# A change to a kernel

A Trainium2 kernel in raw Bass. Each change is traced through the code before it is run; then its result is given, and at the end why.

## The inputs

From the reference program:

~~~python
kernel_name = 'mk_adj_resnorm_d2_adj_768_4b7732'
~~~

The reference program's inputs, by name, type and shape:

~~~text
x: float32 [128, 64, 768]
adj: bool [128, 64, 64]
L0_gnn_W: float32 [12, 768, 64]
L0_gnn_b: float32 [64]
L0_gnn_w_src: float32 [12, 64, 1]
L0_gnn_w_dst: float32 [12, 64, 1]
L0_gnn_H_w: float32 [768, 768]
L0_gnn_H_b: float32 [768]
L1_gnn_Wq: float32 [768, 768]
L1_gnn_bq: float32 [768]
L1_gnn_Wk: float32 [768, 768]
L1_gnn_bk: float32 [768]
L1_gnn_Wv: float32 [768, 768]
L1_gnn_bv: float32 [768]
L1_gnn_Wf: float32 [768, 768]
L1_gnn_bf: float32 [768]
~~~

## The kernel

This version passes the check below. Parts that the changes do not touch are left out, as marked.

~~~python
from contextlib import ExitStack
import concourse.bass as bass
from concourse import mybir
F32 = mybir.dt.float32
F32R = mybir.dt.float32r
U8 = mybir.dt.uint8
I32 = mybir.dt.int32
ALU = mybir.AluOpType
ACT = mybir.ActivationFunctionType
AX_X = mybir.AxisListType.X
P = 128
NODES = 64
D = 768
KC = D // P
HALF = D // 2
HEADS0, E0 = 12, 64
HEADS1, E1 = 6, 128
SCALE1 = float(1.0 / (E1 ** 0.5))
LEAKY = 0.2
MASKED0 = -999.0
MASKED1 = -9000000000000000.0
EPS = 1e-5
RSQRT_SEED = float(0x5F3759DF)
LAYER0_UNROLL = 4
LAYER1_UNROLL = 2
GT = 2
GN = GT * P
def banks(ps):
    return ps[:, :, 0:HALF]
def halves(sb):
    return sb.rearrange("p (b n) -> p b n", b=2)
def per_head(sb, heads):
    return sb.rearrange("p (a m) -> p a m", a=heads)
def over(col, heads, n):
    return col.unsqueeze(2).to_broadcast([col.shape[0], heads, n])
def rsqrt_steps(dve, var, y, q, seed, eps, done):
    r = seed.bitcast(F32)
    done(dve.tensor_scalar(var, var, eps, None, ALU.add))
    done(dve.tensor_single_scalar(seed, var.bitcast(I32), 1, ALU.arith_shift_right))
    done(dve.tensor_scalar(y.bitcast(I32), seed, -1.0, RSQRT_SEED, ALU.mult, ALU.add))
    for _ in range(2):
        done(dve.tensor_scalar(q, y, y, var, ALU.mult, ALU.mult))
        done(dve.tensor_scalar(r, q, 0.375, -1.25, ALU.mult, ALU.add))
        done(dve.tensor_scalar(r, r, q, 1.875, ALU.mult, ALU.add))
        done(dve.tensor_scalar(y, y, r, None, ALU.mult))
RSQRT_STEPS = 11
def split_weights(nc, block, sources, stage, w_hi, w_lo, sem):
    units = [(m, c) for m in range(len(sources)) for c in range(KC)]
    slots = stage.shape[1]
# ... lines 50 to 52 left out
    def load(sp):
        for n, (m, c) in enumerate(units):
            if n >= slots:
                sp.wait_ge(lo_done, n - slots + 1)
            sp.dma_start(stage[:, n % slots, :], sources[m][c * P:(c + 1) * P, :]).then_inc(loaded[n % slots], 16)
    def hi(act):
        for n, (m, c) in enumerate(units):
            act.wait_ge(loaded[n % slots], 16 * (n // slots + 1))
            act.copy(w_hi[:, m, c, :], stage[:, n % slots, :]).then_inc(hi_done, 1)
    def lo(dve):
        for n, (m, c) in enumerate(units):
            dve.wait_ge(hi_done, n + 1)
            dve.tensor_tensor(w_lo[:, m, c, :], stage[:, n % slots, :], w_hi[:, m, c, :].bitcast(F32),
                              ALU.subtract).then_inc(lo_done, 1)
    return load, hi, lo, lo_done, len(units)
def product(pe, out, left, right):
    terms = [(c, a, b) for c in range(KC) for a, b in ((0, 0), (0, 1), (1, 0))]
    for n, (c, a, b) in enumerate(terms):
        ins = pe.matmul(out, left[a][c], right[b][c], start=(n == 0), stop=(n == len(terms) - 1))
    return ins
def identity(pool, ident, ones, sem_ones, sem_ident):
    pool.wait_ge(sem_ones, 1)
    pool.affine_select(out=ident, in_=ones, compare_op=ALU.is_equal, fill=0.0, base=0,
                       pattern=[[-1, P]], channel_multiplier=1).then_inc(sem_ident, 1)
def layer0(nc, x, adj, W, b, w_src, w_dst, Ht, H_b, x1):
    NT = x.shape[0] // P
# ... lines 79 to 81 left out
    with ExitStack() as ctx:
        def sb(name, shape, dt=F32):
            return ctx.enter_context(nc.sbuf_tensor("L0_" + name, shape, dt))
        def sem(name):
            return ctx.enter_context(nc.semaphore("L0_" + name))
# ... lines 87 to 101 left out
        logits = sb("logits", [P, D])
# ... lines 103 to 106 left out
        probsT = sb("probsT", [P, HEADS0, P])
# ... lines 108 to 126 left out
        def psum(name):
            return ctx.enter_context(nc.psum_tensor("L0_" + name, [P, 2, 512], F32))
# ... lines 129 to 131 left out
        ps_pt = psum("ps_pt")
        x_in = [sem(f"x_in{s}") for s in range(4)]
        x1_stored = [sem(f"x1_stored{s}") for s in range(2)]
        consts_in, memsets, ident_ok, graph_ok, bd_zero = (
            sem(n) for n in ("consts_in", "memsets", "ident_ok", "graph_ok", "bd_zero"))
# ... lines 137 to 153 left out
        def steps(eng, step, last):
            U = LAYER0_UNROLL
            for T in range(U):
                step(T, T, lambda d: 0 <= T + d < NT)
            with eng.Fori(1, NT // U - 1) as i:
                for u in range(U):
                    step(i * U + u, u, lambda d: True)
            for T in range(NT - U, last):
                step(T, T % U, lambda d: 0 <= T + d < NT)
        def x_use(T, u):
            return (T - u) * 8 + 32
        def x1_use(T, u):
            return (T - 4 - u % 2) * 8 + 16
        def copy_block(act, parity, g):
            rows = slice(parity * NODES, (parity + 1) * NODES)
            s = slice(g * NODES, (g + 1) * NODES)
            out = probsT[s, :, s].rearrange("p (b c two) n -> p b c two n", b=2, two=2)[:, :, :, parity, :]
            src_ = banks(ps_pt)[rows, :, :].rearrange("p b (c n) -> p b c n", c=KC // 2)[:, :, :, s]
            return act.copy(out, src_)
        @block.sync
        def _(sp):
            for t in range(4):
                sp.dma_start(x_tok[:, t, :], x_t[t]).then_inc(x_in[t], 16)
                sp.dma_start(adj_u8[:, t, :], adj_t[t]).then_inc(x_in[t], 16)
            w_load(sp)
            for out, row in ((b_less1, b), (wsrc_all, w_src), (wdst_all, w_dst), (Hb_all, H_b)):
                sp.dma_start(out[:, :], row.partition_broadcast(P)).then_inc(consts_in, 16)
            def step(T, u, has):
                if has(4):
                    sp.wait_ge(delta_done, T + 1)
                    sp.wait_ge(x2_done, T + 1)
                    sp.dma_start(x_tok[:, u, :], x_t[T + 4]).then_inc(x_in[u], 16)
                    sp.dma_start(adj_u8[:, u, :], adj_t[T + 4]).then_inc(x_in[u], 16)
                if has(-1):
                    sp.wait_ge(norm_done, T)
                    sp.dma_start(x1_t[T - 1], x1_out[:, (u + 1) % 2, :]).then_inc(x1_stored[(u + 1) % 2], 16)
            steps(sp, step, NT + 1)
            for s in range(2):
                sp.wait_ge(x1_stored[s], 16 * (NT // 2))
        @block.gpsimd
        def _(pool):
            pool.memset(ones[:, :], 1.0).then_inc(memsets, 1)
            identity(pool, ident[:, :], ones[:, :], memsets, ident_ok)
            pool.wait_ge(graph_ok, 6)
            pool.wait_ge(consts_in, 64)
            pool.tensor_scalar(b_less1[:, :], b_less1[:, :], -1.0, None, ALU.add).then_inc(memsets, 1)
            pool.wait_ge(memsets, 2)
            def step(T, u, has):
                if has(-2):
                    pool.wait_ge(att_done, T - 1)
                    pool.tensor_tensor(per_head(att[:, :], HEADS0), per_head(att[:, :], HEADS0),
                                       b_less1[:, :].unsqueeze(1).to_broadcast([P, HEADS0, E0]),
                                       ALU.add).then_inc(attb_done, 1)
                if has(0):
                    pool.wait_ge(tanh_done, T + 1)
                    if has(-1):
                        pool.wait_ge(src_done, T)
                    pool.tensor_tensor(th_src[:, :], th[:, :], wsrc_all[:, :], ALU.mult).then_inc(thsrc_done, 1)
                    pool.wait_ge(dst_done, T + 1)
                    if has(-1):
                        pool.wait_ge(bc_done, T)
                    pool.tensor_tensor(
                        per_head(dst_diag[:, :], HEADS0), over(dst[:, :], HEADS0, NODES),
                        node_of[:, :].unsqueeze(1).to_broadcast([P, HEADS0, NODES]), ALU.mult).then_inc(diag_done, 1)
                if has(-2):
                    pool.wait_ge(elu_sum, T - 1)
                    pool.tensor_tensor(feat[:, :], feat[:, :], x_tok[:, (u - 2) % 4, :],
                                       ALU.subtract).then_inc(delta_done, 1)
                    pool.wait_ge(delta_done, T - 1)
                    pool.wait_ge(gate_done, 2 * (T - 1))
                    pool.tensor_tensor(feat[:, :], feat[:, :], gate[:, u % 2, :], ALU.mult).then_inc(gated_done, 1)
                    pool.wait_ge(gated_done, T - 1)
                    pool.wait_ge(x2_done, T - 1)
                    pool.tensor_tensor(x1_out[:, u % 2, :], x1_out[:, u % 2, :], feat[:, :], ALU.add).then_inc(y_done, 1)
            steps(pool, step, NT + 2)
        @block.scalar
        def _(act):
            act.wait_ge(bd_zero, 1)
            def transposed_hi(u):
                act.copy(xT_hi[:, u % 2, :, :].rearrange("p (b c) n -> p b (c n)", b=2),
                         banks(ps_xa)).then_inc(hi_done, 1)
# ... lines 235 to 237 left out
            def exps(T, u, heads):
                for a in heads:
                    act.activation(per_head(probs[:, :], HEADS0)[:, a, :], per_head(logits[:, :], HEADS0)[:, a, :],
                                   ACT.Exp, bias=neg_max[:, a:a + 1],
                                   accum_out=row_sum[:, (u - 1) % 2, a:a + 1]).then_inc(exp_done, 1)
            def step(T, u, has):
# ... lines 244 to 261 left out
                if has(0):
# ... lines 263 to 268 left out
                    act.activation(not_adj[:, u % 2, :], adj_u8[:, u, :], ACT.Copy, scale=-1.0,
                                   bias=1.0).then_inc(mask_done, 1)
                if has(-2):
                    act.wait_ge(attb_done, T - 1)
                    if has(-3):
                        act.wait_ge(y_done, T - 2)
                    act.activation(feat[:, :], att[:, :], ACT.Relu, scale=-1.0, bias=-1.0).then_inc(relu_done, 1)
                    act.wait_ge(relu_done, T - 1)
                    act.activation(feat[:, :], feat[:, :], ACT.Exp, scale=-1.0).then_inc(elu_done, 1)
# ... lines 278 to 287 left out
                if has(-1):
# ... lines 289 to 291 left out
                    act.wait_ge(gate_done, 2 * T - 1)
                    act.activation(g, g, ACT.Copy, scale=0.5, bias=0.5).then_inc(gate_done, 1)
                if has(-3):
                    act.wait_ge(shift_done, T - 2)
                    out = x1_out[:, (u + 1) % 2, :]
                    act.activation(out, out, ACT.Identity, scale=rstd[:, 0:1],
                                   bias=shift[:, 0:1]).then_inc(norm_done, 1)
            steps(act, step, NT + 3)
        @block.vector
        def _(dve):
            def transposed_lo(u):
                dve.tensor_tensor(xT_lo[:, u % 2, :, :].rearrange("p (b c) n -> p b (c n)", b=2), banks(ps_xa),
                                  xT_hi[:, u % 2, :, :].bitcast(F32).rearrange("p (b c) n -> p b (c n)", b=2),
                                  ALU.subtract).then_inc(lo_done, 1)
            dve.memset(probsT[:, :, :], 0.0).then_inc(bd_zero, 1)
            dve.memset(same_graph[:, :], 0.0).then_inc(graph_ok, 1)
            dve.wait_ge(graph_ok, 1)
            for g in range(2):
                dve.memset(same_graph[g * NODES:(g + 1) * NODES, g * NODES:(g + 1) * NODES], 1.0).then_inc(graph_ok, 1)
            dve.memset(masked[:, :], MASKED0).then_inc(graph_ok, 1)
            dve.wait_ge(ident_ok, 1)
            for g in range(2):
                s = slice(g * NODES, (g + 1) * NODES)
                dve.tensor_copy(node_of[s, :], ident[s, s]).then_inc(graph_ok, 1)
            dve.wait_ge(bd_zero, 1)
            dve.wait_ge(hi_done, 1)
            transposed_lo(0)
            w_split_lo(dve)
            dve.wait_ge(consts_in, 64)
            dve.wait_ge(graph_ok, 4)
            def step(T, u, has):
                if has(-2):
# ... lines 324 to 327 left out
                    dve.tensor_tensor(
                        att[:, :].rearrange("p (b a e) -> p b a e", b=2, e=E0),
                        banks(ps_xa).rearrange("p b (a e) -> p b a e", e=E0),
                        row_inv[:, :].rearrange("p (b a) -> p b a", b=2).unsqueeze(3)
                        .to_broadcast([P, 2, HEADS0 // 2, E0]), ALU.mult).then_inc(att_done, 1)
                if has(-1):
                    dve.wait_ge(bc_done, T)
# ... lines 335 to 337 left out
                    dve.tensor_tensor(
                        logits[:, :].rearrange("p (b a m) -> p b a m", b=2, m=NODES),
                        banks(ps_pt).rearrange("p b (a m) -> p b a m", m=NODES),
                        src[:, (u - 1) % 2, :].rearrange("p (b a) -> p b a", b=2).unsqueeze(3)
                        .to_broadcast([P, 2, HEADS0 // 2, NODES]), ALU.add).then_inc(sum_done, 1)
                    dve.wait_ge(sum_done, T)
                    dve.scalar_tensor_tensor(out=logits[:, :], in0=logits[:, :], scalar=LEAKY, in1=logits[:, :],
                                             op0=ALU.mult, op1=ALU.max).then_inc(leaky_done, 1)
                    dve.wait_ge(graph_ok, 4)
                    dve.wait_ge(leaky_done, T)
                    dve.wait_ge(mask_done, T)
                    dve.copy_predicated(
                        per_head(logits[:, :], HEADS0),
                        not_adj[:, (u - 1) % 2, :].unsqueeze(1).to_broadcast([P, HEADS0, NODES]),
                        masked[:, 0:1].unsqueeze(2).to_broadcast([P, HEADS0, NODES])).then_inc(masked_done, 1)
                    dve.wait_ge(masked_done, T)
                    dve.tensor_reduce(neg_max[:, :], per_head(logits[:, :], HEADS0), AX_X, ALU.max,
                                      negate=True).then_inc(max_done, 1)
                if has(1):
                    dve.wait_ge(hi_done, T + 2)
                    transposed_lo(u + 1)
                if has(0):
                    dve.wait_ge(tanh_done, T + 1)
                    dve.tensor_tensor(th_dst[:, :], th[:, :], wdst_all[:, :], ALU.mult).then_inc(thdst_done, 1)
                    dve.wait_ge(thdst_done, T + 1)
                    if has(-1):
                        dve.wait_ge(diag_done, T)
                    dve.tensor_reduce(dst[:, :], per_head(th_dst[:, :], HEADS0), AX_X, ALU.add).then_inc(dst_done, 1)
                    dve.wait_ge(thsrc_done, T + 1)
                    dve.tensor_reduce(src[:, u % 2, :], per_head(th_src[:, :], HEADS0), AX_X,
                                      ALU.add).then_inc(src_done, 1)
                if has(-2):
                    dve.wait_ge(elu_done, T - 1)
                    dve.scalar_tensor_tensor(out=feat[:, :], in0=att[:, :], scalar=-1.0, in1=feat[:, :],
                                             op0=ALU.max, op1=ALU.add).then_inc(elu_sum, 1)
                if has(-3):
                    out = x1_out[:, (u + 1) % 2, :]
# ... lines 375 to 377 left out
                    ins.then_inc(stat_done, 1)
                    dve.wait_ge(consts_in, 64)
                    dve.wait_ge(stat_done, T - 2)
                    dve.bn_aggr(mean_var[:, :], stats[:, :, :]).then_inc(mv_done, 1)
# ... lines 382 to 385 left out
                    def done(ins):
                        n[0] += 1
                        ins.then_inc(newton, 1)
                        dve.wait_ge(newton, (T - 3) * RSQRT_STEPS + n[0])
                    rsqrt_steps(dve, mean_var[:, 1:2], rstd[:, :], tmp[:, :], seed[:, :], EPS, done)
                    assert n[0] == RSQRT_STEPS
                    dve.tensor_scalar(shift[:, :], mean_var[:, 0:1], rstd[:, 0:1], -1.0, ALU.mult,
                                      ALU.mult).then_inc(shift_done, 1)
                if has(0):
                    dve.wait_ge(g_done, T + 1)
                    if has(-2):
                        dve.wait_ge(gated_done, T - 1)
                    dve.tensor_tensor(halves(gate[:, u % 2, :]), banks(ps_g), halves(Hb_all[:, :]),
                                      ALU.add).then_inc(z_done, 1)
            steps(dve, step, NT + 3)
        @block.tensor
        def _(pe):
            pe.wait_ge(ident_ok, 1)
            pe.wait_ge(graph_ok, 3)
            def transpose_x(T, u):
                pe.wait_ge(x_in[u % 4], x_use(T, u % 4))
                for c in range(KC):
                    ins = pe.transpose(banks(ps_xa)[:, c // 3, (c % 3) * P:(c % 3 + 1) * P],
                                       x_tok[:, u % 4, c * P:(c + 1) * P], ident[:, :])
                ins.then_inc(xT_done, 1)
            def project(ps, matrix, half, u):
                cols = slice(half * HALF, (half + 1) * HALF)
                return product(pe, ps[:, half, 0:HALF],
                               [[xT[:, u % 2, c, :] for c in range(KC)] for xT in (xT_hi, xT_lo)],
                               [[w[:, matrix, c, cols] for c in range(KC)] for w in (w_hi, w_lo)])
            transpose_x(0, 0)
            pe.wait_ge(w_ready, w_units)
            def step(T, u, has):
                if has(0):
                    pe.wait_ge(lo_done, T + 1)
                    if has(-1):
                        pe.wait_ge(h_copied, T)
                    project(ps_h, 0, 0, u)
                if has(1):
                    if has(-2):
                        pe.wait_ge(att_done, T - 1)
                    transpose_x(T + 1, u + 1)
                if has(0):
                    project(ps_h, 0, 1, u).then_inc(h_done, 1)
                    if has(-1):
                        pe.wait_ge(z_done, T)
                    project(ps_g, 1, 0, u)
                if has(-1):
                    pe.wait_ge(exp_done, HEADS0 * T)
                    for c in range(KC):
                        ins = pe.transpose(banks(ps_pt)[:, c // 3, (c % 3) * P:(c % 3 + 1) * P],
                                           probs[:, c * P:(c + 1) * P], ident[:, :])
                    ins.then_inc(pt_done, 1)
                if has(0):
                    project(ps_g, 1, 1, u).then_inc(g_done, 1)
                if has(-1):
                    pe.wait_ge(ptc_done, T)
                if has(0):
                    pe.wait_ge(diag_done, T + 1)
                    for s in range(2):
                        ins = pe.matmul(ps_pt[:, s, 0:HALF], same_graph[:, :],
                                        dst_diag[:, s * HALF:(s + 1) * HALF], start=True, stop=True)
                    ins.then_inc(bc_done, 1)
                if has(-1):
                    if has(1):
                        pe.wait_ge(lo_done, T + 2)
                    for a in range(HEADS0):
                        half, at = a // 6, (a % 6) * E0
                        ins = pe.matmul(ps_xa[:, half, at:at + E0], probsT[:, a, :],
                                        h_tok[:, (u - 1) % 2, a * E0:(a + 1) * E0], start=True, stop=True)
                    ins.then_inc(pv_done, 1)
            steps(pe, step, NT + 1)
def layer1(nc, x1, adj, Wq, bq, Wk, bk, Wv, bv, Wf, bf, out):
    NG = x1.shape[0] // GN
    PAIRS = HEADS1 // 2
    PN = 2 * GT
    x1_g = x1.rearrange("(g t p) d -> g p t d", t=GT, p=P)
    out_g = out.rearrange("(g t p) d -> g p t d", t=GT, p=P)
    adj_g = adj.rearrange("(g t p) m -> g p t m", t=GT, p=P)
    with ExitStack() as ctx:
        def sb(name, shape, dt=F32):
            return ctx.enter_context(nc.sbuf_tensor("L1_" + name, shape, dt))
        def sem(name):
            return ctx.enter_context(nc.semaphore("L1_" + name))
        w_hi = sb("w_hi", [P, 4, KC, D], F32R)
        w_lo = sb("w_lo", [P, 4, KC, D], F32R)
        x_tok = sb("x_tok", [P, 2, GT, D])
        adj_u8 = sb("adj_u8", [P, 2, GT, NODES], U8)
        mask = sb("mask", [P, 2, GT, NODES])
        xT_hi = sb("xT_hi", [P, KC, GN], F32R)
        xT_lo = sb("xT_lo", [P, KC, GN], F32R)
        v_tok = sb("v_tok", [P, GT, D])
        qT = sb("qT", [P, 2, 2, GN])
        kT = sb("kT", [P, 2, GN])
        logits = sb("logits", [P, PN, NODES])
        neg_max = sb("neg_max", [P, PN])
        probs = sb("probs", [P, PN, NODES])
        row_sum = sb("row_sum", [P, PN])
        row_inv = sb("row_inv", [P, PN])
        probsT = sb("probsT", [P, PN, P])
        cT_hi = sb("cT_hi", [P, KC, GN], F32R)
        cT_lo = sb("cT_lo", [P, KC, GN], F32R)
        bq_col, bk_col, bv_col = (sb(n, [P, HEADS1]) for n in ("bq_col", "bk_col", "bv_col"))
        bf_all = sb("bf_all", [P, D])
        stats = sb("stats", [P, GT, 2, 6])
        mean_var = sb("mean_var", [P, GT, 2])
        rstd = sb("rstd", [P, GT])
        tmp = sb("tmp", [P, GT])
        seed = sb("seed", [P, GT], I32)
        ident = sb("ident", [P, P])
        ones = sb("ones", [P, P])
        def psum(name):
            return ctx.enter_context(nc.psum_tensor("L1_" + name, [P, 512], F32))
        ps_q, ps_k, ps_s, ps_pt, ps_c = (psum(n) for n in ("ps_q", "ps_k", "ps_s", "ps_pt", "ps_c"))
        ps_a = [psum(f"ps_a{i}") for i in range(3)]
        v_bank = [0, 1, 2, 0]
        o_bank = [1, 2, 0, 1]
        ps_x = [ps_q, ps_k, ps_s]
        x_in = [sem(f"x_in{s}") for s in range(2)]
        stored = [sem(f"stored{s}") for s in range(2)]
        consts_in, memsets, ident_ok, bd_zero = (sem(n) for n in ("consts_in", "memsets", "ident_ok", "bd_zero"))
        xT_done, hi_done, lo_done = sem("xT_done"), sem("xT_hi_done"), sem("xT_lo_done")
        v_done, v_copied, o_done, o_added = (sem(n) for n in ("v_done", "v_copied", "o_done", "o_added"))
        q_done, q_copied, k_done, k_copied, s_done = (
            sem(n) for n in ("q_done", "q_copied", "k_done", "k_copied", "s_done"))
        mask_done, logit_done, max_done, exp_done, inv_done, probs_done = (
            sem(n) for n in ("mask_done", "logit_done", "max_done", "exp_done", "inv_done", "probs_done"))
        pt_done, ptc_act, ptc_dve, c_done, c_hi, c_lo = (
            sem(n) for n in ("pt_done", "ptc_act", "ptc_dve", "c_done", "c_hi", "c_lo"))
        biased, stat_done, mv_done, newton, norm_done = (
            sem(n) for n in ("biased", "stat_done", "mv_done", "newton", "norm_done"))
        block = ctx.enter_context(nc.Block())
        w_load, w_split_hi, w_split_lo, w_ready, w_units = split_weights(
            nc, block, [Wq, Wk, Wv, Wf], x_tok.rearrange("p s t d -> p (s t) d"), w_hi, w_lo, sem)
        def groups(eng, body):
            U = LAYER1_UNROLL
            for G in range(U):
                body(G, G, G == 0, False)
            with eng.Fori(1, NG // U - 1) as i:
                for s in range(U):
                    body(i * U + s, s, False, False)
            for G in range(NG - U, NG):
                body(G, G % U, False, G == NG - 1)
        def x_use(G, s):
            return (G - s) * 16 + 32
        @block.sync
        def _(sp):
            w_load(sp)
            sp.dma_start(bf_all[:, :], bf.partition_broadcast(P)).then_inc(consts_in, 16)
            for col, bias in ((bq_col, bq), (bk_col, bk), (bv_col, bv)):
                sp.dma_start(col[:, :], bias).then_inc(consts_in, 16)
            sp.wait_ge(w_ready, w_units)
            for G in range(2):
                sp.dma_start(x_tok[:, G], x1_g[G]).then_inc(x_in[G], 16)
                sp.dma_start(adj_u8[:, G], adj_g[G]).then_inc(x_in[G], 16)
            def body(G, s, first, last):
                more = not isinstance(G, int) or G + 2 < NG
                sp.wait_ge(norm_done, GT * (G + 1))
                sp.dma_start(out_g[G], x_tok[:, s]).then_inc(stored[s], 16)
                if more:
                    sp.dma_start(adj_u8[:, s], adj_g[G + 2]).then_inc(x_in[s], 16)
                    sp.wait_ge(stored[s], (G - s) * 8 + 16)
                    sp.dma_start(x_tok[:, s], x1_g[G + 2]).then_inc(x_in[s], 16)
            groups(sp, body)
            for s in range(2):
                sp.wait_ge(stored[s], 16 * (NG // 2))
        @block.gpsimd
        def _(pool):
            pool.memset(ones[:, :], 1.0).then_inc(memsets, 1)
            identity(pool, ident[:, :], ones[:, :], memsets, ident_ok)
            pool.wait_ge(consts_in, 64)
            def body(G, s, first, last):
                pool.wait_ge(xT_done, 3 * (G + 1))
                for t in range(GT):
                    pool.tensor_tensor(x_tok[:, s, t], x_tok[:, s, t], bf_all[:, :], ALU.add).then_inc(biased, 1)
            groups(pool, body)
        def copy_block(copy, t, g, signal):
            s = slice(g * NODES, (g + 1) * NODES)
            out_ = probsT[s, :, s].rearrange("p (h t) n -> p h t n", t=GT)[:, :, t, :]
            src_ = ps_pt[t * NODES:(t + 1) * NODES, 0:2 * P].rearrange("p (h n) -> p h n", h=2)[:, :, s]
            copy(out_, src_).then_inc(signal, 1)
        @block.scalar
        def _(act):
            w_split_hi(act)
            act.wait_ge(bd_zero, 1)
            act.wait_ge(consts_in, 64)
            def transposed_hi(G):
                for n in range(3):
                    act.wait_ge(xT_done, 3 * G + n + 1)
                    act.copy(xT_hi[:, 2 * n:2 * n + 2, :],
                             ps_x[n][:, :].rearrange("p (c n) -> p c n", c=2)).then_inc(hi_done, 1)
            def heads_out(dst, ps, col, j, signal):
                for h in range(2):
                    a = 2 * j + h
                    act.activation(dst[h], ps[:, h * GN:(h + 1) * GN], ACT.Identity,
                                   bias=col[:, a:a + 1]).then_inc(signal, 1)
            def q_out(G, j):
                act.wait_ge(q_done, PAIRS * G + j + 1)
                heads_out([qT[:, j % 2, h, :] for h in range(2)], ps_q, bq_col, j, q_copied)
            def k_out(G, j):
                act.wait_ge(k_done, PAIRS * G + j + 1)
                heads_out([kT[:, h, :] for h in range(2)], ps_k, bk_col, j, k_copied)
            def exps(G, j, first):
                act.wait_ge(max_done, PAIRS * G + j + 1)
                for k in range(PN):
                    act.activation(probs[:, k, :], logits[:, k, :], ACT.Exp, bias=neg_max[:, k:k + 1],
                                   accum_out=row_sum[:, k:k + 1]).then_inc(exp_done, 1)
            def probs_out(G, j):
                act.wait_ge(pt_done, PAIRS * G + j + 1)
                for g in range(2):
                    copy_block(act.copy, 0, g, ptc_act)
            def context_hi(G, j):
                act.wait_ge(c_done, PAIRS * G + j + 1)
                heads_out([cT_hi[:, 2 * j + h, :] for h in range(2)], ps_c, bv_col, j, c_hi)
            transposed_hi(0)
            def body(G, s, first, last):
                act.wait_ge(x_in[s], x_use(G, s))
                if not first:
                    act.wait_ge(logit_done, 2 * PAIRS * G)
                act.activation(mask[:, s], adj_u8[:, s], ACT.Copy, scale=-MASKED1, bias=MASKED1).then_inc(mask_done, 1)
                for n in range(2 * GT):
                    act.wait_ge(v_done, 2 * GT * G + n + 1)
                    act.copy(v_tok[:, n // 2, (n % 2) * HALF:(n % 2 + 1) * HALF],
                             ps_a[v_bank[n]][:, 0:HALF]).then_inc(v_copied, 1)
                q_out(G, 0)
                k_out(G, 0)
                q_out(G, 1)
                exps(G, 0, first)
                k_out(G, 1)
                probs_out(G, 0)
                q_out(G, 2)
                exps(G, 1, False)
                context_hi(G, 0)
                k_out(G, 2)
                probs_out(G, 1)
                exps(G, 2, False)
                context_hi(G, 1)
                probs_out(G, 2)
                context_hi(G, 2)
                if not last:
                    transposed_hi(G + 1)
            groups(act, body)
        @block.vector
        def _(dve):
            dve.memset(probsT[:, :, :], 0.0).then_inc(bd_zero, 1)
            w_split_lo(dve)
            dve.wait_ge(bd_zero, 1)
            dve.wait_ge(consts_in, 64)
            def transposed_lo(G):
                for n in range(3):
                    dve.wait_ge(hi_done, 3 * G + n + 1)
                    dve.tensor_tensor(xT_lo[:, 2 * n:2 * n + 2, :],
                                      ps_x[n][:, :].rearrange("p (c n) -> p c n", c=2),
                                      xT_hi[:, 2 * n:2 * n + 2, :].bitcast(F32), ALU.subtract).then_inc(lo_done, 1)
            def logits_of(G, j, s):
                dve.wait_ge(s_done, PAIRS * G + j + 1)
                if j == 0:
                    dve.wait_ge(mask_done, G + 1)
                for g in range(2):
                    r = slice(g * NODES, (g + 1) * NODES)
                    dve.scalar_tensor_tensor(
                        out=logits[r].rearrange("p (h t) m -> p h t m", t=GT),
                        in0=ps_s[r, :].rearrange("p (h t m) -> p h t m", h=2, t=GT)[:, :, :, r],
                        scalar=SCALE1, in1=mask[r, s].unsqueeze(1).to_broadcast([NODES, 2, GT, NODES]),
                        op0=ALU.mult, op1=ALU.add).then_inc(logit_done, 1)
                dve.wait_ge(logit_done, 2 * (PAIRS * G + j + 1))
                dve.tensor_reduce(neg_max[:, :], logits[:, :, :], AX_X, ALU.max, negate=True).then_inc(max_done, 1)
            def normalise(G, j):
                dve.wait_ge(exp_done, PN * (PAIRS * G + j + 1))
                dve.reciprocal(row_inv[:, :], row_sum[:, :]).then_inc(inv_done, 1)
                dve.wait_ge(inv_done, PAIRS * G + j + 1)
                dve.tensor_tensor(probs[:, :, :], probs[:, :, :], over(row_inv[:, :], PN, NODES),
                                  ALU.mult).then_inc(probs_done, 1)
            def probs_out(G, j):
                dve.wait_ge(pt_done, PAIRS * G + j + 1)
                for g in range(2):
                    copy_block(dve.tensor_copy, 1, g, ptc_dve)
            def context_lo(G, j):
                dve.wait_ge(c_hi, 2 * (PAIRS * G + j + 1))
                for h in range(2):
                    a = 2 * j + h
                    dve.scalar_tensor_tensor(out=cT_lo[:, a, :], in0=ps_c[:, h * GN:(h + 1) * GN],
                                             scalar=bv_col[:, a:a + 1], in1=cT_hi[:, a, :].bitcast(F32),
                                             op0=ALU.add, op1=ALU.subtract).then_inc(c_lo, 1)
            transposed_lo(0)
            def body(G, s, first, last):
                logits_of(G, 0, s)
                normalise(G, 0)
                probs_out(G, 0)
                logits_of(G, 1, s)
                normalise(G, 1)
                context_lo(G, 0)
                probs_out(G, 1)
                logits_of(G, 2, s)
                normalise(G, 2)
                context_lo(G, 1)
                probs_out(G, 2)
                context_lo(G, 2)
                if not last:
                    transposed_lo(G + 1)
                dve.wait_ge(biased, GT * (G + 1))
                for n in range(2 * GT):
                    t, cols = n // 2, slice((n % 2) * HALF, (n % 2 + 1) * HALF)
                    dve.wait_ge(o_done, 2 * GT * G + n + 1)
                    dve.tensor_tensor(x_tok[:, s, t, cols], ps_a[o_bank[n]][:, 0:HALF], x_tok[:, s, t, cols],
                                      ALU.add).then_inc(o_added, 1)
                    dve.wait_ge(o_added, 2 * GT * G + n + 1)
                    ins = dve.bn_stats(stats[:, t, n % 2, :], x_tok[:, s, t, cols])
                ins.then_inc(stat_done, 1)
                dve.wait_ge(consts_in, 64)
                dve.wait_ge(stat_done, G + 1)
                for t in range(GT):
                    dve.bn_aggr(mean_var[:, t, :], stats[:, t]).then_inc(mv_done, 1)
                dve.wait_ge(mv_done, GT * (G + 1))
                n = [0]
                def done(ins):
                    n[0] += 1
                    ins.then_inc(newton, 1)
                    dve.wait_ge(newton, G * GT * RSQRT_STEPS + n[0])
                for t in range(GT):
                    c = slice(t, t + 1)
                    rsqrt_steps(dve, mean_var[:, t, 1:2], rstd[:, c], tmp[:, c], seed[:, c], EPS, done)
                assert n[0] == GT * RSQRT_STEPS
                for t in range(GT):
                    dve.tensor_scalar(x_tok[:, s, t], x_tok[:, s, t], mean_var[:, t, 0:1], rstd[:, t:t + 1],
                                      ALU.subtract, ALU.mult).then_inc(norm_done, 1)
            groups(dve, body)
        @block.tensor
        def _(pe):
            def transpose_x(G, s):
                pe.wait_ge(x_in[s], x_use(G, s))
                for n in range(3):
                    for c in range(2):
                        for t in range(GT):
                            ins = pe.transpose(ps_x[n][:, c * GN + t * P:c * GN + (t + 1) * P],
                                               x_tok[:, s, t, (2 * n + c) * P:(2 * n + c + 1) * P], ident[:, :])
                    ins.then_inc(xT_done, 1)
            def nodes(T, t):
                return [[x[:, c, t * P:(t + 1) * P] for c in range(KC)] for x in T]
            def weights(matrix, cols):
                return [[w[:, matrix, c, cols] for c in range(KC)] for w in (w_hi, w_lo)]
            xT, cT = (xT_hi, xT_lo), (cT_hi, cT_lo)
            all_nodes = [[x[:, c, :] for c in range(KC)] for x in xT]
            def value(G, n, first):
                if n < 2:
                    if not first:
                        pe.wait_ge(o_added, 2 * GT * G - 1 + n)
                elif n == 3:
                    pe.wait_ge(v_copied, 2 * GT * G + 1)
                product(pe, ps_a[v_bank[n]][:, 0:HALF], nodes(xT, n // 2),
                        weights(2, slice((n % 2) * HALF, (n % 2 + 1) * HALF))).then_inc(v_done, 1)
            def query_or_key(matrix, ps, j, signal):
                for h in range(2):
                    a = 2 * j + h
                    ins = product(pe, ps[:, h * GN:(h + 1) * GN],
                                  weights(matrix, slice(a * E1, (a + 1) * E1)), all_nodes)
                ins.then_inc(signal, 1)
            def query(G, j):
                if j > 0:
                    pe.wait_ge(q_copied, 2 * (PAIRS * G + j))
                query_or_key(0, ps_q, j, q_done)
            def key(G, j):
                if j > 0:
                    pe.wait_ge(k_copied, 2 * (PAIRS * G + j))
                query_or_key(1, ps_k, j, k_done)
            def scores(G, j):
                pe.wait_ge(q_copied, 2 * (PAIRS * G + j + 1))
                pe.wait_ge(k_copied, 2 * (PAIRS * G + j + 1))
                for h in range(2):
                    for t in range(GT):
                        n = slice(t * P, (t + 1) * P)
                        ins = pe.matmul(ps_s[:, (h * GT + t) * P:(h * GT + t + 1) * P], qT[:, j % 2, h, n],
                                        kT[:, h, n], start=True, stop=True)
                ins.then_inc(s_done, 1)
            def transpose_probs(G, j):
                pe.wait_ge(probs_done, PAIRS * G + j + 1)
                for h in range(2):
                    ins = pe.transpose(ps_pt[:, h * P:(h + 1) * P],
                                       probs[:, h * GT:(h + 1) * GT, :].rearrange("p t m -> p (t m)"), ident[:, :])
                ins.then_inc(pt_done, 1)
            def context(G, j, first):
                pe.wait_ge(ptc_act, 2 * (PAIRS * G + j + 1))
                pe.wait_ge(ptc_dve, 2 * (PAIRS * G + j + 1))
                pe.wait_ge(v_copied, 2 * GT * (G + 1))
                if j > 0 or not first:
                    pe.wait_ge(c_lo, 2 * (PAIRS * G + j))
                for h in range(2):
                    for t in range(GT):
                        a = 2 * j + h
                        ins = pe.matmul(ps_c[:, h * GN + t * P:h * GN + (t + 1) * P],
                                        v_tok[:, t, a * E1:(a + 1) * E1], probsT[:, h * GT + t, :],
                                        start=True, stop=True)
                ins.then_inc(c_done, 1)
            def output(G, n, pair):
                if pair == 0:
                    if n < 3:
                        pe.wait_ge(v_copied, 2 * GT * G + n + 2)
                    else:
                        pe.wait_ge(o_added, 2 * GT * G + 1)
                pe.wait_ge(c_lo, 2 * (PAIRS * G + pair + 1))
                left = nodes(cT, n // 2)
                right = weights(3, slice((n % 2) * HALF, (n % 2 + 1) * HALF))
                for c in (2 * pair, 2 * pair + 1):
                    for k, (a, b) in enumerate(((0, 0), (0, 1), (1, 0))):
                        ins = pe.matmul(ps_a[o_bank[n]][:, 0:HALF], left[a][c], right[b][c],
                                        start=(c == 0 and k == 0), stop=(c == KC - 1 and k == 2))
                if pair == PAIRS - 1:
                    ins.then_inc(o_done, 1)
            pe.wait_ge(ident_ok, 1)
            pe.wait_ge(w_ready, w_units)
            transpose_x(0, 0)
            def body(G, s, first, last):
                pe.wait_ge(lo_done, 3 * (G + 1))
                for n in range(2 * GT):
                    value(G, n, first)
                query(G, 0)
                key(G, 0)
                query(G, 1)
                scores(G, 0)
                key(G, 1)
                transpose_probs(G, 0)
                query(G, 2)
                scores(G, 1)
                context(G, 0, first)
                key(G, 2)
                transpose_probs(G, 1)
                output(G, 0, 0)
                scores(G, 2)
                context(G, 1, first)
                output(G, 1, 0)
                output(G, 2, 0)
                transpose_probs(G, 2)
                output(G, 0, 1)
                output(G, 1, 1)
                context(G, 2, first)
                if not last:
                    transpose_x(G + 1, 1 - s)
                output(G, 2, 1)
                for n in range(3):
                    output(G, n, 2)
                for pair in range(PAIRS):
                    output(G, 3, pair)
            groups(pe, body)
def two_graph_layers(nc, x, adj, W0, b0, w_src, w_dst, H_t, H_b, Wq, bq, Wk, bk, Wv, bv, Wf, bf, out):
    x1 = nc.dram_tensor("x1_scratch", list(x.shape), F32).ap()
    layer0(nc, x, adj, W0, b0, w_src, w_dst, H_t, H_b, x1)
    layer1(nc, x1, adj, Wq, bq, Wk, bk, Wv, bv, Wf, bf, out)
def kernel(x, adj, L0_gnn_W, L0_gnn_b, L0_gnn_w_src, L0_gnn_w_dst, L0_gnn_H_w, L0_gnn_H_b, L1_gnn_Wq, L1_gnn_bq,
# ... lines 834 to 837 left out
    B, N, _ = x.shape
    def head_columns(bias):
        return np.ascontiguousarray(np.asarray(bias).reshape(HEADS1, E1).T)
    arrays = {
        "x": np.asarray(x).reshape(B * N, D),
# ... lines 843 to 855 left out
    args = [nc.dram_tensor(n, a.shape, mybir.dt.from_np(a.dtype), kind="ExternalInput").ap()
            for n, a in arrays.items()]
    args.append(nc.dram_tensor("out", (B * N, D), F32, kind="ExternalOutput").ap())
    two_graph_layers(nc, *args)
    result = run_bass_kernel_spmd(nc, [arrays], core_ids=[0])
    return result.results[0]["out"].reshape(B, N, D)
~~~

## The check

Each version is built for the chip and then run in the instruction-level simulator with its race detector on. The run must end, and the outputs must be finite and agree with the reference within bounds. A version can fail by a data race, a semaphore race, a deadlock, NaN or inf, wrong values, a read of memory that it has not written, or a refusal by the build. The simulator fills memory that was never written with NaN and refuses most reads of bytes that still belong to an earlier tile.

## Change 1, to the kernel above

~~~diff
--- before.py
+++ after.py
@@ -482,7 +482,7 @@
         probs = sb("probs", [P, PN, NODES])
         row_sum = sb("row_sum", [P, PN])
         row_inv = sb("row_inv", [P, PN])
-        probsT = sb("probsT", [P, PN, P])
+        probsT = sb("probsT", [P, PN, NODES])
         cT_hi = sb("cT_hi", [P, KC, GN], F32R)
         cT_lo = sb("cT_lo", [P, KC, GN], F32R)
         bq_col, bk_col, bv_col = (sb(n, [P, HEADS1]) for n in ("bq_col", "bk_col", "bv_col"))
@@ -496,14 +496,16 @@
         ones = sb("ones", [P, P])
         def psum(name):
             return ctx.enter_context(nc.psum_tensor("L1_" + name, [P, 512], F32))
-        ps_q, ps_k, ps_s, ps_pt, ps_c = (psum(n) for n in ("ps_q", "ps_k", "ps_s", "ps_pt", "ps_c"))
+        ps_q, ps_k, ps_sp = (psum(n) for n in ("ps_q", "ps_k", "ps_sp"))
+        ps_s, ps_pt = ps_sp[:, 0:2 * P], ps_sp[:, 2 * P:4 * P]
+        ps_c = ctx.enter_context(nc.psum_tensor("L1_ps_c", [P, 2, 512], F32))
         ps_a = [psum(f"ps_a{i}") for i in range(3)]
         v_bank = [0, 1, 2, 0]
         o_bank = [1, 2, 0, 1]
-        ps_x = [ps_q, ps_k, ps_s]
+        ps_x = [ps_q, ps_k, ps_sp]
         x_in = [sem(f"x_in{s}") for s in range(2)]
         stored = [sem(f"stored{s}") for s in range(2)]
-        consts_in, memsets, ident_ok, bd_zero = (sem(n) for n in ("consts_in", "memsets", "ident_ok", "bd_zero"))
+        consts_in, memsets, ident_ok = (sem(n) for n in ("consts_in", "memsets", "ident_ok"))
         xT_done, hi_done, lo_done = sem("xT_done"), sem("xT_hi_done"), sem("xT_lo_done")
         v_done, v_copied, o_done, o_added = (sem(n) for n in ("v_done", "v_copied", "o_done", "o_added"))
         q_done, q_copied, k_done, k_copied, s_done = (
@@ -561,13 +563,16 @@
             groups(pool, body)
         def copy_block(copy, t, g, signal):
             s = slice(g * NODES, (g + 1) * NODES)
-            out_ = probsT[s, :, s].rearrange("p (h t) n -> p h t n", t=GT)[:, :, t, :]
-            src_ = ps_pt[t * NODES:(t + 1) * NODES, 0:2 * P].rearrange("p (h n) -> p h n", h=2)[:, :, s]
+            out_ = probsT[s, :, :].rearrange("p (h t) n -> p h t n", t=GT)[:, :, t, :]
+            src_ = ps_pt[t * NODES:(t + 1) * NODES, :].rearrange("p (h n) -> p h n", h=2)[:, :, s]
             copy(out_, src_).then_inc(signal, 1)
+        def context_of(h):
+            return ps_c[:, :, h * P:(h + 1) * P].rearrange("p g (t n) -> p t g n", t=GT)
+        def by_graph(sb_head):
+            return sb_head.rearrange("p (t g n) -> p t g n", t=GT, g=2)
         @block.scalar
         def _(act):
             w_split_hi(act)
-            act.wait_ge(bd_zero, 1)
             act.wait_ge(consts_in, 64)
             def transposed_hi(G):
                 for n in range(3):
@@ -596,12 +601,15 @@
                     copy_block(act.copy, 0, g, ptc_act)
             def context_hi(G, j):
                 act.wait_ge(c_done, PAIRS * G + j + 1)
-                heads_out([cT_hi[:, 2 * j + h, :] for h in range(2)], ps_c, bv_col, j, c_hi)
+                for h in range(2):
+                    a = 2 * j + h
+                    act.activation(by_graph(cT_hi[:, a, :]), context_of(h), ACT.Identity,
+                                   bias=bv_col[:, a:a + 1]).then_inc(c_hi, 1)
             transposed_hi(0)
             def body(G, s, first, last):
                 act.wait_ge(x_in[s], x_use(G, s))
                 if not first:
-                    act.wait_ge(logit_done, 2 * PAIRS * G)
+                    act.wait_ge(logit_done, PAIRS * G)
                 act.activation(mask[:, s], adj_u8[:, s], ACT.Copy, scale=-MASKED1, bias=MASKED1).then_inc(mask_done, 1)
                 for n in range(2 * GT):
                     act.wait_ge(v_done, 2 * GT * G + n + 1)
@@ -627,9 +635,7 @@
             groups(act, body)
         @block.vector
         def _(dve):
-            dve.memset(probsT[:, :, :], 0.0).then_inc(bd_zero, 1)
             w_split_lo(dve)
-            dve.wait_ge(bd_zero, 1)
             dve.wait_ge(consts_in, 64)
             def transposed_lo(G):
                 for n in range(3):
@@ -641,14 +647,12 @@
                 dve.wait_ge(s_done, PAIRS * G + j + 1)
                 if j == 0:
                     dve.wait_ge(mask_done, G + 1)
-                for g in range(2):
-                    r = slice(g * NODES, (g + 1) * NODES)
-                    dve.scalar_tensor_tensor(
-                        out=logits[r].rearrange("p (h t) m -> p h t m", t=GT),
-                        in0=ps_s[r, :].rearrange("p (h t m) -> p h t m", h=2, t=GT)[:, :, :, r],
-                        scalar=SCALE1, in1=mask[r, s].unsqueeze(1).to_broadcast([NODES, 2, GT, NODES]),
-                        op0=ALU.mult, op1=ALU.add).then_inc(logit_done, 1)
-                dve.wait_ge(logit_done, 2 * (PAIRS * G + j + 1))
+                dve.scalar_tensor_tensor(
+                    out=logits.rearrange("p (h t) m -> p h t m", t=GT),
+                    in0=ps_s.rearrange("p (h t m) -> p h t m", h=2, t=GT),
+                    scalar=SCALE1, in1=mask[:, s].unsqueeze(1).to_broadcast([P, 2, GT, NODES]),
+                    op0=ALU.mult, op1=ALU.add).then_inc(logit_done, 1)
+                dve.wait_ge(logit_done, PAIRS * G + j + 1)
                 dve.tensor_reduce(neg_max[:, :], logits[:, :, :], AX_X, ALU.max, negate=True).then_inc(max_done, 1)
             def normalise(G, j):
                 dve.wait_ge(exp_done, PN * (PAIRS * G + j + 1))
@@ -664,9 +668,11 @@
                 dve.wait_ge(c_hi, 2 * (PAIRS * G + j + 1))
                 for h in range(2):
                     a = 2 * j + h
-                    dve.scalar_tensor_tensor(out=cT_lo[:, a, :], in0=ps_c[:, h * GN:(h + 1) * GN],
-                                             scalar=bv_col[:, a:a + 1], in1=cT_hi[:, a, :].bitcast(F32),
-                                             op0=ALU.add, op1=ALU.subtract).then_inc(c_lo, 1)
+                    for t in range(GT):
+                        dve.scalar_tensor_tensor(out=by_graph(cT_lo[:, a, :])[:, t], in0=context_of(h)[:, t],
+                                                 scalar=bv_col[:, a:a + 1],
+                                                 in1=by_graph(cT_hi[:, a, :].bitcast(F32))[:, t],
+                                                 op0=ALU.add, op1=ALU.subtract).then_inc(c_lo, 1)
             transposed_lo(0)
             def body(G, s, first, last):
                 logits_of(G, 0, s)
@@ -751,11 +757,16 @@
             def scores(G, j):
                 pe.wait_ge(q_copied, 2 * (PAIRS * G + j + 1))
                 pe.wait_ge(k_copied, 2 * (PAIRS * G + j + 1))
+                if j > 0:
+                    pe.wait_ge(ptc_act, 2 * (PAIRS * G + j))
+                    pe.wait_ge(ptc_dve, 2 * (PAIRS * G + j))
                 for h in range(2):
                     for t in range(GT):
-                        n = slice(t * P, (t + 1) * P)
-                        ins = pe.matmul(ps_s[:, (h * GT + t) * P:(h * GT + t + 1) * P], qT[:, j % 2, h, n],
-                                        kT[:, h, n], start=True, stop=True)
+                        for g in range(2):
+                            n = slice(t * P + g * NODES, t * P + (g + 1) * NODES)
+                            k = h * GT + t
+                            ins = pe.matmul(ps_s[g * NODES:(g + 1) * NODES, k * NODES:(k + 1) * NODES],
+                                            qT[:, j % 2, h, n], kT[:, h, n], start=True, stop=True)
                 ins.then_inc(s_done, 1)
             def transpose_probs(G, j):
                 pe.wait_ge(probs_done, PAIRS * G + j + 1)
@@ -768,13 +779,15 @@
                 pe.wait_ge(ptc_dve, 2 * (PAIRS * G + j + 1))
                 pe.wait_ge(v_copied, 2 * GT * (G + 1))
                 if j > 0 or not first:
-                    pe.wait_ge(c_lo, 2 * (PAIRS * G + j))
+                    pe.wait_ge(c_lo, PN * (PAIRS * G + j))
                 for h in range(2):
                     for t in range(GT):
-                        a = 2 * j + h
-                        ins = pe.matmul(ps_c[:, h * GN + t * P:h * GN + (t + 1) * P],
-                                        v_tok[:, t, a * E1:(a + 1) * E1], probsT[:, h * GT + t, :],
-                                        start=True, stop=True)
+                        for g in range(2):
+                            a, k = 2 * j + h, h * GT + t
+                            m = slice(g * NODES, (g + 1) * NODES)
+                            ins = pe.matmul(ps_c[:, g, k * NODES:(k + 1) * NODES],
+                                            v_tok[m, t, a * E1:(a + 1) * E1], probsT[m, k, :],
+                                            start=True, stop=True)
                 ins.then_inc(c_done, 1)
             def output(G, n, pair):
                 if pair == 0:
@@ -782,7 +795,7 @@
                         pe.wait_ge(v_copied, 2 * GT * G + n + 2)
                     else:
                         pe.wait_ge(o_added, 2 * GT * G + 1)
-                pe.wait_ge(c_lo, 2 * (PAIRS * G + pair + 1))
+                pe.wait_ge(c_lo, PN * (PAIRS * G + pair + 1))
                 left = nodes(cT, n // 2)
                 right = weights(3, slice((n % 2) * HALF, (n % 2 + 1) * HALF))
                 for c in (2 * pair, 2 * pair + 1):
~~~

### Trace

1. The hunks, all in `layer1`, in order.
- `probsT` shrinks from `[P, 4, 128]` to `[P, 4, 64]`.
- `ps_s` and `ps_pt` become columns 0:256 and 256:512 of one bank, `ps_sp`; `ps_c` becomes two banks; `ps_x[2]` is all of `ps_sp`; semaphore `bd_zero` goes.
- `copy_block` takes new views; `context_of` and `by_graph` are new; ScalarE loses its `bd_zero` wait.
- `context_hi` writes through the new views; ScalarE's `logit_done` wait becomes `PAIRS * G`.
- VectorE loses the memset of `probsT` and its wait.
- `logits_of` becomes one instruction with one `logit_done` increment.
- `context_lo` becomes four instructions, four `c_lo` increments.
- `scores` gains waits on `ptc_act` and `ptc_dve`, and issues 8 matmuls, one per graph.
- `context` waits on `c_lo` with `PN`, and issues 8 matmuls into `ps_c[:, g]`.
- `output` waits on `c_lo` with `PN`.

2. PSUM space: `ps_q`, `ps_k`, `ps_sp` take 3 banks, `ps_c` takes 2, `ps_a` takes 3. That is 8 of 8 banks. SBUF use falls.

3. Is `probsT` read unwritten without the memset? `copy_block` writes `probsT[s, :, :]` at planes `h*2+t`, both `h`, 64 columns. ScalarE has t=0 and VectorE has t=1, each for g=0,1. All 128 partitions, 4 planes and 64 columns are written before `context`, which waits `ptc_act` and `ptc_dve` at `2 * (PAIRS * G + j + 1)`. The removed block carried only the `bd_zero` waits, which guarded only the zeros.

4. Indices. The transpose of `probs[:, 2h:2h+2, :]` gives partition `t*64+m`, column `h*128 + g*64 + n`. The copy puts it at `probsT[g*64+m, h*2+t, n]`. `context` contracts `v_tok[m, t, head]` (64 x 128) with `probsT[m, k, :]` (64 x 64), both starting at partition `g*64`, into `ps_c[:, g, k*64:(k+1)*64]`. `context_of(h)` takes columns `h*128 + t*64 + n` of bank g, which is k = 2h+t; `by_graph` orders tokens `t*128 + g*64 + n`, as `nodes` expects. The two row tiles, g=0 and g=1, write different banks, which meets the row-tile rule in the Trainium skill, "PSUM — Partial Sum Buffer". In `scores`, the output starts at partition `g*64`, 64 columns per k, and the four k fill 0:256; `logits_of` reads exactly that as (h, t, m). Every matmul of `scores` and `context` has `start=True, stop=True`, so a cleared written-bit costs no partial sum.

5. Counts. `logit_done` rises by 1 per pair: VectorE waits 1, 2, 3 for G=0, then 4, 5, 6. ScalarE at G=1 waits 3, all of group 0. `c_lo` rises by 4 per pair and `PN` = 4: `context(0,1)` waits 4, `context(1,0)` waits 12, `output(0,n,2)` waits 12. `c_hi` still rises by 2 per pair. For the last group, `output` waits `4 * 3 * NG`, the final total. The counts agree.

6. The shared bank. The same skill page states that two engines on one bank and quadrant collide even at disjoint columns, reads against reads included, so each such pair of accesses to `ps_sp` needs an order.
- `transpose_probs(G,j)` after `logits_of(G,j)`: TensorE waits `probs_done`, which follows `exp_done`, `max_done` and the wait on `logit_done`. Ordered.
- `probs_out` on both engines at once: ScalarE reads partitions 0:64, VectorE 64:128, different quadrants.
- `scores(G,1)` after `probs_out(G,0)`: the new waits are 2 and 2 at G=0, j=1; 4 and 4 at j=2; 8 and 8 at G=1, j=1. These are the totals after the previous pair.
- `logits_of(G,1)` against ScalarE's `probs_out(G,0)`: it waits `s_done`, raised by matmuls issued behind the `ptc_act` wait.
- `transpose_probs(G,1)` over the bytes `probs_out(G,0)` read: the same waits lie earlier on TensorE's queue.
- `scores(G,0)` has no such wait; the last readers are `transposed_hi` and `transposed_lo`, and `body` opens with `pe.wait_ge(lo_done, 3 * (G + 1))`, each `lo_done` behind a `hi_done` wait.
- `transpose_x(G+1)` writes all 512 columns, now including `ps_pt`. It follows `context(G, 2)`, which waits `ptc_act` and `ptc_dve` at 6 for G=0, so the copies are complete; `logits_of(G,2)` is covered through `probs_done`.
No unordered pair turns up.

7. Do the new waits close a cycle? At G=0, `scores(0,1)` needs `q_copied` 4, `k_copied` 4 and both `ptc` at 2. ScalarE runs `q_out(1)`, `exps(0)`, `k_out(1)`, `probs_out(0)`; these need `query(1)`, `max_done` 1, `key(1)` and `transpose_probs(0)`, all ahead of `scores(0,1)` on TensorE. VectorE's `probs_out(0)` follows `normalise(0)` and needs `pt_done` 1. For `scores(0,2)`, ScalarE's `probs_out(1)` sits behind `context_hi(0)` and `k_out(2)`, fed by `context(0)` and `key(2)`, both earlier. VectorE's `probs_out(1)` sits behind `context_lo(0)`, which needs `c_hi` 2. `output(0,0,0)` needs `c_lo` 4 from the same `context_lo(0)`. Later groups shift the numbers and add waits on the previous group's work (`logit_done`, `o_added`, `c_lo`), so every wait is met.

8. `ps_c`. ScalarE reads both banks after `c_done`; VectorE reads after `c_hi` reaches the pair's total of 2, so ScalarE has finished. The next `context` waits for all four `c_lo`. The four neighbouring VectorE instructions write disjoint parts of `cT_lo`, one per head and token range, and read nothing a neighbour writes. Only columns 0:256 of each bank are read, all written.

9. `probsT` reuse: the copies of pair j+1 wait `pt_done`, raised by a transpose issued after `context(G,j)`; the Trainium skill, "TensorE: Matmul & The Clock Gate", states that matmuls start and end in program order, and a transpose is a matmul.

10. Operand legality. The new `logits_of` has one PSUM tensor input; its SBUF input and output start at partition 0. Its three free dims and the broadcast mask have the form of the old instruction, over 128 partitions. `context_lo` has two free dims per operand, one PSUM input, and `bv_col` and `cT_hi` both start at partition 0. The `context_hi` activation has three free dims within four-dimensional patterns, with element steps 64, 512, 1 in PSUM and 128, 64, 1 in SBUF, well inside 16 bits. Matmul operands start at partitions 0 or 64, which are legal tile positions. The semaphores in `split_weights` are partly left out and untouched.

11. Weighing. Space fits exactly, counts agree, indices match, no cycle forms. The riskiest new access is TensorE writing `ps_s` while the engines still copy out of `ps_pt` in the same bank; `pe.wait_ge(ptc_act, 2 * (PAIRS * G + j))` and its `ptc_dve` twin close it. The remaining risk is a refusal of the 64-wide tiles or new views at build. The version is expected to pass.

Verdict before the run: it passes the check (chance of passing: 77 in 100).

### Result

The version passed the check. It also gave the right result on a Trainium2 chip.

## Why change 1 passed

A near version failed with a data race:

~~~text
PsumBankConflict: PSUM bank conflict (core 0): PE WRITE(L1_ps_sp) and the earlier Activation READ(L1_ps_sp) both use PSUM bank 2, partitions 0-31, and nothing orders them: the earlier instruction is Activation instruction #1722 and engine PE is only synchronized with Activation instructions through #1720.
Prior Instruction I-3522 : ACT TensorCopy out=[dt.float32@L1_probsT_set+16384:[[256, 64], [128, 2], [1, 64]]] in=[dt.float32@L1_ps_sp_set+320:[[512, 64], [128, 2], [1, 64]]]  update:S[L1_ptc_act]++1
[cut]
~~~

From that version to this one:

~~~diff
--- before.py
+++ after.py
@@ -758,4 +758,7 @@
                 pe.wait_ge(q_copied, 2 * (PAIRS * G + j + 1))
                 pe.wait_ge(k_copied, 2 * (PAIRS * G + j + 1))
+                if j > 0:
+                    pe.wait_ge(ptc_act, 2 * (PAIRS * G + j))
+                    pe.wait_ge(ptc_dve, 2 * (PAIRS * G + j))
                 for h in range(2):
                     for t in range(GT):
~~~

The weak place is the merged bank: `ps_s, ps_pt = ps_sp[:, 0:2 * P], ps_sp[:, 2 * P:4 * P]`. The deciding rule comes from the skill page cited in step 6: two engines on one bank and quadrant collide even at disjoint columns. The message agrees with it.

The near version lacked the `j > 0` waits in `scores`. Its message names I-3522, ScalarE's `copy_block` for g=1: source offset 320 is 256 + 64, inside `ps_pt`, on partitions 0:64, and it raises `ptc_act`. The TensorE instruction is cut off; it is likely a g=0 matmul of `scores(G, 1)`, writing 64 of the columns 0:256. ScalarE runs `k_out(G, 1)` and then `probs_out(G, 0)`, so the `k_copied` wait ends just before the two copies. That fits "through #1720" against #1722, the second copy.

In the kernel before the change, `scores` had no such waits, and separate banks for `ps_s` and `ps_pt` protected it. Here `pe.wait_ge(ptc_act, 2 * (PAIRS * G + j))` holds the matmuls until both copies of the previous pair finish: 2 at G=0, j=1, and 4 at j=2. The `ptc_dve` wait does the same for VectorE's copies on partitions 64:128; no run of a version lacking only that wait is shown. For j=0, `pe.wait_ge(lo_done, 3 * (G + 1))` covers the bank's last readers.

The trace in hindsight. Step 6 decided the case: it treated `ps_sp` as one bank, paired `scores(G,1)` with `probs_out(G,0)`, and closed the pair with the new waits, whose values 2, 4 and 8 recount correctly. Step 11 named that same access, and the near version's message confirms it as the live risk.

Step 10 rested partly on a guess that the builder accepts the new views and the 64-wide matmul tiles. The build accepted them and the chip run gave the right result, which settles the doubt left in step 11. Step 10's remark on `split_weights` concerns left-out lines, and the verdict did not depend on it.

To carry over. When a change packs two PSUM tensors into one bank, list every access by one engine to either part against every access by another engine to the other part on the same quadrants, reads against reads included, and find what orders each pair. Disjoint columns do not separate them.
